# A change to a kernel

A Trainium2 kernel in raw Bass. Each change is traced through the code before it is run; then its result is given, and at the end why.

## The inputs

From the reference program:

~~~python
kernel_name = 'mk_macaron_d1_jaxref_r8_068b1b'
_drawn_inputs = setup_inputs
def setup_inputs(seed: int=0):
    np.random.seed(seed)
    _w = jnp.asarray
    def _L0_attn_setup():
        import jax, jax.numpy as jnp
        import numpy as np
        HEADS = 16
        PHI = (1.0 + np.sqrt(5.0)) / 2.0
        def phi_bias(L):
            pos = jnp.arange(L, dtype=jnp.float32) * PHI % 1.0
            dist = jnp.abs(pos[:, None] - pos[None, :])
            return jnp.log(jnp.exp(-dist) + 1e-08)
        key = jax.random.key(seed)
        k1, k2, k3, k4 = jax.random.split(key, 4)
        B, L, D = (2, 256, 128)
        x = jax.random.normal(k1, (B, L, D), dtype=jnp.float32)
        w_qkv = jax.random.normal(k2, (D, 3 * D), dtype=jnp.float32) * D ** (-0.5)
        w_proj = jax.random.normal(k3, (D, D), dtype=jnp.float32) * D ** (-0.5)
        b_proj = jax.random.normal(k4, (D,), dtype=jnp.float32) * 0.01
        return {'x': x, 'w_qkv': w_qkv, 'w_proj': w_proj, 'b_proj': b_proj}
    _L0_attn_in = _L0_attn_setup()
    def _L0_ffn_setup():
        import jax, jax.numpy as jnp
        import numpy as np
        DIM = 128
        HIDDEN = 512
        E = 8
        B, S = (2, 512)
        key = jax.random.key(seed)
        ks = jax.random.split(key, 8)
        sd = 1.0 / np.sqrt(DIM)
        sh = 1.0 / np.sqrt(HIDDEN)
        return {'x': jax.random.normal(ks[0], (B, S, DIM), dtype=jnp.float32), 'router_w': jax.random.uniform(ks[1], (DIM, E), jnp.float32, -sd, sd), 'router_b': jax.random.uniform(ks[2], (E,), jnp.float32, -sd, sd), 'w1': jax.random.uniform(ks[3], (E, DIM, 2 * HIDDEN), jnp.float32, -sd, sd), 'b1': jax.random.uniform(ks[4], (E, 2 * HIDDEN), jnp.float32, -sd, sd), 'w2': jax.random.uniform(ks[5], (E, HIDDEN, DIM), jnp.float32, -sh, sh), 'b2': jax.random.uniform(ks[6], (E, DIM), jnp.float32, -sh, sh)}
    _L0_ffn_in = _L0_ffn_setup()
    _d = {'L0_attn_x': _L0_attn_in['x'], 'L0_attn_w_qkv': _L0_attn_in['w_qkv'], 'L0_attn_w_proj': _L0_attn_in['w_proj'], 'L0_attn_b_proj': _L0_attn_in['b_proj'], 'L0_ffn_router_w': _L0_ffn_in['router_w'], 'L0_ffn_router_b': _L0_ffn_in['router_b'], 'L0_ffn_w1': _L0_ffn_in['w1'], 'L0_ffn_b1': _L0_ffn_in['b1'], 'L0_ffn_w2': _L0_ffn_in['w2'], 'L0_ffn_b2': _L0_ffn_in['b2']}
    _x0 = _d['L0_attn_x']
    _d['L0_attn_x'] = jax.random.normal(jax.random.fold_in(jax.random.key(seed), 1), (4, 1024, 128), dtype=_x0.dtype)
    del _x0
    return _d
def setup_inputs(seed=0):
    import zlib
    import numpy as np
    out = dict(_drawn_inputs(seed))
    spreads = {}
    factors = {'L0_attn_b_proj': 3.85, 'L0_ffn_b1': 3.219}
    for name, (base, spread) in spreads.items():
        noise = np.random.default_rng([zlib.crc32(name.encode()), seed]).standard_normal(out[name].shape)
        drawn = base * np.exp(spread * noise) if base else spread * noise
        out[name] = jnp.asarray(drawn.astype(out[name].dtype))
    for name, factor in factors.items():
        out[name] = (out[name] * factor).astype(out[name].dtype)
    return out
~~~

## The kernel

This version passes the check below. Parts that the changes do not touch are left out, as marked.

~~~python
from contextlib import ExitStack
import concourse.bass as bass
from concourse import mybir
P = 128
D = 128
B, L = 4, 1024
NTOK = B * L
NT = NTOK // P
HEADS, DH = 16, 8
NHEAD = B * HEADS
E, HID = 8, 512
ET = NT + E - 1
REGION = NTOK + P
SPARE = E - 1
ROW = 2 * D + 1
W1 = 2 * HID + 2 * HID // P
KT = L // P
HALF = 512
# ... lines 19 to 29 left out
SLOTSTEP = DH * DIMSTEP
BATCHSTEP = len(KSEQ) * SLOTSTEP
PBLK = L
LEAD = 3
XBUF = 4
# ... lines 35 to 37 left out
ACT = mybir.ActivationFunctionType
AX = mybir.AxisListType
F32 = mybir.dt.float32
BF16 = mybir.dt.bfloat16
I32 = mybir.dt.int32
C_ID, C_TRI, C_ONE, C_IOTA, C_BASE, C_CARRY, C_TOK, C_TILE = 0, 128, 256, 384, 392, 400, 440, 472
C_DIAG = C_TILE + ET
C_END = C_DIAG + KT * P
class Mem:
    def __init__(self, nc, ctx):
        self.nc, self.ctx = nc, ctx
    def sb(self, name, shape, dt=F32):
        return self.ctx.enter_context(self.nc.sbuf_tensor(name, shape, dt))
    def ps(self, name, shape, dt=F32):
        return self.ctx.enter_context(self.nc.psum_tensor(name, shape, dt))
    def sem(self, name):
        return self.ctx.enter_context(self.nc.semaphore(name))
def scatter_group(nc, pool, d, g, n):
    row = ROW
    for t in range(4 * n, 4 * n + 4):
        pool.indirect_dma_start(
            out=d.sorted[g.turn], out_offset=bass.IndirectOffsetOnAxis(ap=g.pos[:, t:t + 1], axis=0),
# ... lines 60 to 93 stand in the diff
    nc.vector.tensor_tensor_scan(p.end[:], g.const[0:1, C_ONE:C_ONE + E], p.pad[:], 0.0, ALU.mult, ALU.add)
    nc.vector.tensor_scalar(p.step[:], p.pad[:], -1.0, float(REGION), ALU.mult, ALU.add)
    dve.drain()
# ... lines 97 to 113 stand in the diff
        m = Mem(nc, ctx)
        def sem(name):
            return m.sem(f"s_{name}_first")
        def sb(name, shape, dt=F32):
            return m.sb(f"{name}_first", shape, dt)
# ... lines 119 to 124 left out
        s_var, s_std, s_xn, s_tp, s_xT, s_used = (
            sem(n) for n in ("var", "std", "xn", "tp", "xT", "used"))
        xn, xt = g.xn, g.xt
        s_src = [sem(f"src{n}") for n in range(groups)]
# ... lines 129 to 132 left out
        s_upto, s_rank, s_read, s_pos = sem("upto"), sem("rank"), sem("read"), sem("pos")
        plan = Plan(m, "first", psL[groups % 2])
        s_small = sem("small")
# ... lines 136 to 141 left out
        def _(sp):
            sp.dma_start(g.const[:, 0:C_DIAG], d.const[:, 0:C_DIAG]).then_inc(s_small, 16)
            sp.dma_start(g.wr[:], d.router_w).then_inc(s_small, 16)
            sp.dma_start(g.br[:], d.router_b.partition_broadcast(P)).then_inc(s_small, 16)
# ... lines 146 to 154 stand in the diff
            sp.dma_start(g.const[:, C_DIAG:], d.const[:, C_DIAG:]).then_inc(g.s_later, 16)
# ... lines 156 to 166 stand in the diff
            pool.wait_ge(g.s_put, 16 * NT)
        @block.vector
        def _(dve):
            def normalise(n):
                s = n % 2
                for j in range(4):
                    last = nc.vector.tensor_scalar(
                        xn[:, 4 * n + j, 0:D], xt[:, 4 * n + j, :],
                        mv[:, s, j, 0:1], rstd[:, s, j:j + 1], ALU.subtract, ALU.mult)
                last.then_inc(s_xn, 1)
# ... lines 177 to 240 left out
        def _(pe):
            pe.wait_ge(s_small, 3 * 16)
            def turn(n):
                s = n % 2
                pe.wait_ge(s_xn, n + 1)
                if n >= 2:
                    pe.wait_ge(s_xT, n - 1)
                for j in range(4):
                    last = nc.tensor.transpose(psT[s][:, j * D:(j + 1) * D], xn[:, 4 * n + j, 0:D], g.ident)
                last.then_inc(s_tp, 1)
            def use(n):
# ... lines 252 to 255 left out
                for j in range(4):
                    last = nc.tensor.matmul(psL[s][:, j * E:(j + 1) * E], xT[:, s, j * D:(j + 1) * D],
# ... lines 258 to 278 left out
        def _(act):
            for t in range(-2, groups + 1):
# ... lines 281 to 285 left out
                    nc.scalar.copy(xT[:, s, :], psT[s][:]).then_inc(s_xT, 1)
                n, s = t + 2, t % 2
# ... lines 288 to 294 stand in the diff
        m = Mem(nc, ctx)
        def banks(name):
# ... lines 297 to 304 left out
        s_src = [m.sem(f"s_src{n}_attend") for n in range(groups)]
        s_var, s_std, s_xn, s_tp, s_xT = (m.sem(f"s_{n}_attend") for n in ("var", "std", "xn", "tp", "xT"))
        s_prep, s_qk, s_vp, s_v = (m.sem(f"s_{n}_attend") for n in ("prep", "qk", "vp", "v"))
        s_hi, s_less1, s_mid, s_less2, s_lo = (
            m.sem(f"s_{n}_attend") for n in ("hi", "less1", "mid", "less2", "lo"))
# ... lines 310 to 317 left out
        def _(sp):
# ... lines 319 to 325 left out
            def store(n, z, slot, parts):
                hi = part[:, n % 2, z, 0, :]
                step = 0 if parts == "hh" else HALF
                src = bass.AP(tensor=hi.tensor, offset=hi.offset, ap=[list(hi.ap[0]), [step, len(parts)], [1, HALF]])
                to = bass.AP(tensor=d.qk.tensor,
                             offset=n // 2 * BATCHSTEP + slot * SLOTSTEP + z * L + n % 2 * HALF,
# ... lines 332 to 388 left out
            def project(n, z):
                s = n % 2
                if z == 0:
                    pe.wait_ge(s_xT, n + 1)
                if n >= 2:
                    pe.wait_ge(s_lo, 2 * n - 3 + z)
                nc.tensor.matmul(psQ[z][s][:], g.wqkv[:, z * D:(z + 1) * D], xT[:, s, :],
                                 start=True, stop=True).then_inc(s_qk, 1)
# ... lines 397 to 457 left out
def phase_experts(nc, d, g, tag):
    to = d.results[tag]
    with ExitStack() as ctx:
        m = Mem(nc, ctx)
        xs = m.sb(f"xs{tag}", [P, XBUF, ROW])
        xb = m.sb(f"xb{tag}", [P, XBUF, D])
        ids = m.sb(f"ids{tag}", [P, XBUF], I32)
# ... lines 465 to 469 left out
        warm = m.sb(f"warm{tag}", [1, 1])
# ... lines 471 to 474 left out
        S = {n: m.sem(f"s_{n}{tag}") for n in
             ("xt", "xsT", "w1s", "h", "sig", "hid", "id", "yp", "y", "go")}
# ... lines 477 to 522 left out
        def _(pe):
            pe.wait_ge(g.s_w, 48)
            def step(i, r, at, q):
                s = r % 2
                if live(at, 0):
                    pe.wait_ge(S["xsT"], i + 1)
                    pe.wait_ge(S["w1s"], i + 1)
                    for a, (ps, used) in enumerate(((psG[s], "sig"), (psA[s], "hid"))):
                        if later(at, 0, 2):
                            pe.wait_ge(S[used], i - 1)
                        for c in range(4):
                            lo = (1 - a) * HID + c * P
                            last = nc.tensor.matmul(ps[:, c * P:(c + 1) * P], w1s[:, s, lo:lo + P],
# ... lines 536 to 543 left out
                if live(at, 1):
# ... lines 545 to 548 left out
                    for c in range(4):
                        last = nc.tensor.matmul(psY[1 - s][:, 0:D], hid[:, 1 - s, c * P:(c + 1) * P],
# ... lines 551 to 555 left out
        def _(dve):
            dve.wait_ge(g.s_w, 48)
            nc.vector.tensor_scalar(g.b2, g.b2, 0.5, None, ALU.mult)
            dve.drain()
            def expert(i):
                return dve.value_load(g.eid[0:1, bass.ds(i, 1)], min_val=0, max_val=E - 1)
            def step(i, r, at, q):
                s = r % 2
                if live(at, -1):
                    e = expert(i + 1)
                    if later(at, -1, 2):
                        dve.wait_ge(S["h"], 2 * i)
                        dve.wait_ge(S["hid"], i)
                    nc.vector.tensor_copy(w1s[:, 1 - s, :], g.w1[:, bass.ds(e * W1, W1)])\
                        .then_inc(S["w1s"], 1)
                    dve.wait_ge(s_xs[(r + 1) % XBUF], 16 * (q + (r + 1) // XBUF + 1))
                    if later(at, -1, XBUF):
                        dve.wait_ge(s_st[1 - s], 16 * (2 * q + (r - 3) // 2 + 1))
                    nc.vector.tensor_tensor(xb[:, (r + 1) % XBUF, :], g.b2[:, bass.ds(e * D, D)],
                                            xs[:, (r + 1) % XBUF, D + 1:], ALU.add)
                    nc.vector.tensor_copy(ids[:, (r + 1) % XBUF:(r + 1) % XBUF + 1],
                                          xs[:, (r + 1) % XBUF, D:D + 1]).then_inc(S["id"], 1)
                if live(at, 1):
                    more = xb[:, (r + 3) % XBUF, :]
                    dve.drain()
                    dve.wait_ge(S["yp"], i)
                    if later(at, 1, 2):
                        dve.wait_ge(s_st[1 - s], 16 * (2 * q + (r - 3) // 2 + 1))
                    last = nc.vector.scalar_tensor_tensor(
                        out=y[:, 1 - s, :], in0=psY[1 - s][:, 0:D], scalar=0.5, in1=more,
                        op0=ALU.mult, op1=ALU.add)
                    last.then_inc(S["y"], 1)
                if live(at, 0):
                    if later(at, 0, 2):
                        dve.wait_ge(S["yp"], i - 1)
                    for c in range(4):
                        if c == 0:
                            dve.wait_ge(S["h"], 2 * i + 2)
                            dve.wait_ge(S["sig"], i + 1)
                        last = nc.vector.scalar_tensor_tensor(
# ... lines 596 to 601 left out
        def _(act):
            nc.scalar.activation(warm[:], g.const[0:1, 0:1], ACT.Sigmoid)
            def step(i, r, at, q):
                s = r % 2
                if live(at, 0):
# ... lines 607 to 609 left out
                    for c in range(4):
                        b = 2 * HID + 4 + c
                        last = nc.scalar.activation(sig[:, s, c * P:(c + 1) * P],
# ... lines 613 to 621 left out
def load_den(sp, d, g, b):
    sums = d.sums.rearrange("(b h) e t -> b h e t", h=HEADS)
    sp.dma_start(g.den[:, b % 2, :], sums[b, :, DH, :].rearrange("h (k q) -> h k q", q=P))\
        .then_inc(g.s_den_in[b], 16)
def load_num(sp, d, g, b):
    sums = d.sums.rearrange("(b h) e t -> b h e t", h=HEADS)
    sp.dma_start(g.num[:, b % 2, :], sums[b, :, 0:DH, :]).then_inc(g.s_num_in[b], 16)
def store_rec(sp, d, g, b):
    sp.wait_ge(g.s_rec, b + 1)
    to = bass.AP(tensor=d.rec.tensor, offset=b * (HEADS * L), ap=[[P, P], [1, P]])
    sp.dma_start(to, g.rec[:, b % 2, :]).then_inc(g.s_rec_out[b], 16)
def load_rec(sp, d, g, b):
    sp.wait_ge(g.s_rec_out[b], 16)
    each = bass.AP(tensor=d.rec.tensor, offset=b * (HEADS * L), ap=[[L, HEADS], [0, DH], [1, L]])
    sp.dma_start(g.each[:, b % 2, :], each).then_inc(g.s_each[b], 16)
def load_max_parts(sp, d, g, head, batch, b):
    at = head * (2 * L) + batch * (BATCHSTEP - DIMSTEP)
# ... lines 639 to 643 left out
    at = head * (2 * L) + batch * (BATCHSTEP - DIMSTEP)
# ... lines 645 to 648 left out
def phase_attention_last(nc, d, g):
    with ExitStack() as ctx:
# ... lines 651 to 661 left out
        psE = [m.ps(f"psE{s}", [P, HALF]) for s in range(3)]
        psV = m.ps("psV", [P, HALF])
        s_mr = [m.sem(f"s_mr{n}") for n in range(NBUF)]
        s_one = m.sem("s_one")
        s_s, s_max = m.sem("s_s"), m.sem("s_max")
        s_mp, s_mt = m.sem("s_mp"), m.sem("s_mt")
        s_t, s_exp = m.sem("s_t"), m.sem("s_exp")
        s_diag, s_vst = m.sem("s_diag"), m.sem("s_vst")
        s_pv, s_ev = m.sem("s_pv"), m.sem("s_ev")
        s_os = g.s_os
        groups = NT // 4
        xn, xt = g.xn, g.xt
        aT, xT = m.sb("aT", [P, 2, HALF]), m.sb("xT_last", [P, 2, HALF])
        stats, mv = m.sb("stats_last", [P, 2, 4, 6]), m.sb("mv_last", [P, 2, 4, 2])
        var, std, rstd, less = (m.sb(f"{n}_last", [P, 2, 4]) for n in ("var", "std", "rstd", "less"))
        half_var, root = m.sb("half_var", [P, 4]), m.sb("root", [P, 4])
        bits = m.sb("bits", [P, 4], I32)
# ... lines 679 to 685 stand in the diff
        s_used, s_upto, s_rank, s_read, s_pos = (
            m.sem(f"s_{n}_last") for n in ("used", "upto", "rank", "read", "pos"))
        plan = Plan(m, "last", psL[groups % 2])
        block = ctx.enter_context(nc.Block())
        N = NHEAD
        ORDER = [0, 4, 1, 5, 2, 6, 3, 7]
        TURN = 16 * NBUF
        BANK = [n % 3 for n in range(TURN - 1)] + [1]
# ... lines 694 to 708 left out
        def is_group(n):
            return 0 <= n < groups
        def batch(q, r, head):
            return (q + (r + head) // NBUF) // (HEADS // NBUF)
# ... lines 713 to 718 stand in the diff
                    load_parts(sp, d, g, i + 2, batch(q, r, 2), (r + 2) % NBUF)
                if r % 2 == 1 and live(at, -2):
                    s = (r - 3) // 2 % 2
                    sp.wait_ge(s_ev, 2 * q + (r - 1) // 2)
                    for side in range(2):
# ... lines 724 to 729 stand in the diff
                    for u in range(4):
                        sp.dma_start(qop[b][MAX0:TROWS, :].rearrange("a (t q) -> a t q", q=P)
                                     [:, :, 32 * u:32 * u + 32],
                                     mrow[(r + 1) % 2][32 * u:32 * u + 2 * KT, :]).then_inc(s_mr[b], 16)
# ... lines 734 to 748 stand in the diff
                    store_rec(sp, d, g, 2)
                    load_rec(sp, d, g, 1)
                    sp.wait_ge(s_aT, 2)
                    load_num(sp, d, g, 2)
# ... lines 753 to 771 stand in the diff
            pe.wait_ge(s_one, 5)
            def step(i, r, at, q):
                def weigh(kt):
                    b = r % NBUF
                    for half in range(2):
                        n = 2 * kt + half
                        turn = 16 * b + n
# ... lines 779 to 781 left out
                        if later(at, 0, 1) or n >= BANK_AGE[turn]:
                            pe.wait_ge(s_exp, 16 * i + n + 1 - BANK_AGE[turn])
                        for c in range(4):
                            lo = kt * P + 32 * c
                            last = nc.tensor.matmul(psE[BANK[turn]][32 * c:32 * c + 32, :],
# ... lines 787 to 790 left out
                def score(n):
# ... lines 792 to 796 left out
                    for half in range(2):
                        lo = 32 * (u + half)
                        last = nc.tensor.matmul(psS[n % 2][:, half, :],
# ... lines 800 to 802 left out
                def gather(p):
# ... lines 804 to 811 left out
                    for k in (2 * p, 2 * p + 1):
                        for c in range(4):
                            at_c = k * PBLK + c * QUART
                            last = nc.tensor.matmul(
# ... lines 816 to 831 left out
            def project(n):
                pe.wait_ge(s_aT, n + 1)
                if n >= 1:
                    pe.wait_ge(s_x, n)
                for j in range(4):
                    last = nc.tensor.matmul(psO[:, j * D:(j + 1) * D], aT[:, n % 2, j * D:(j + 1) * D],
                                            g.wproj[:], start=True, stop=True)
                last.then_inc(s_o, 1)
            def turn(n):
                pe.wait_ge(s_xn, n + 1)
                if n >= 1:
                    pe.wait_ge(s_xT, n)
                for j in range(4):
                    last = nc.tensor.transpose(psT[:, j * D:(j + 1) * D], xn[:, 4 * n + j, 0:D], g.ident)
                last.then_inc(s_tp, 1)
            def use(n):
# ... lines 848 to 851 left out
                for j in range(4):
                    last = nc.tensor.matmul(psL[s][:, j * E:(j + 1) * E], xT[:, s, j * D:(j + 1) * D],
                                            g.wr[:], start=True, stop=True)
                last.then_inc(s_used, 1)
            def rank(n):
# ... lines 857 to 864 left out
                if n == groups - 1:
                    nc.tensor.matmul(psL[1 - s][:, 0:E], g.const[:, C_ONE:C_ONE + P], upto[:, s, :, 4],
                                     start=True, stop=True).then_inc(plan.s_cnt, 1)
            def between(at, p):
                if (at, p) == (N - 2, 0):
                    project(0)
                if (at, p) == (N - 2, 2):
                    project(1)
# ... lines 873 to 897 stand in the diff
            for s in range(2):
                nc.vector.memset(vst[s][:, :, DH:VW], 1.0).then_inc(s_one, 1)
            for s in range(2):
                nc.vector.memset(mpart[s][:, 2:4, :], 0.0).then_inc(s_one, 1)
            def step(i, r, at, q):
# ... lines 903 to 919 left out
            def reciprocals(b):
                dve.wait_ge(g.s_den_in[b], 16)
                if b >= 2:
                    dve.wait_ge(g.s_rec_out[b - 2], 16)
                nc.vector.reciprocal(g.rec[:, b % 2, :], g.den[:, b % 2, :]).then_inc(g.s_rec, 1)
            def divide(n):
# ... lines 926 to 936 stand in the diff
                    xt[:, 4 * n:4 * n + 4, :], psO.rearrange("p (j d) -> p j d", d=D),
                    xt[:, 4 * n:4 * n + 4, :], ALU.add).then_inc(s_x, 1)
            def normalise(n):
                s = n % 2
                for j in range(4):
                    last = nc.vector.tensor_scalar(
                        xn[:, 4 * n + j, 0:D], xt[:, 4 * n + j, :],
                        mv[:, s, j, 0:1], rstd[:, s, j:j + 1], ALU.subtract, ALU.mult)
                last.then_inc(s_xn, 1)
            def inverse_root(s):
                nc.vector.tensor_scalar(bits[:], var[:, s, :].bitcast(I32), 1, None, ALU.logical_shift_right)
                nc.vector.tensor_scalar(half_var[:], var[:, s, :], -0.5, None, ALU.mult)
                dve.drain()
# ... lines 950 to 966 left out
            for t in range(-2, groups + 1):
                turned, fresh, ahead = t + 1, t + 2, t + 3
# ... lines 969 to 973 left out
                if choose:
                    dve.wait_ge(s_used, t + 1)
                    nc.vector.tensor_tensor(
                        logit[:, s], psL[s][:, 0:4 * E].rearrange("p (j e) -> p j e", e=E),
                        g.br[:].unsqueeze(1).to_broadcast([P, 4, E]), ALU.add)
                dve.drain()
                if choose:
                    nc.vector.tensor_reduce(best[:, s], logit[:, s], AX.X, ALU.max)
# ... lines 982 to 987 stand in the diff
                if is_group(fresh):
                    for j in range(4):
                        nc.vector.bn_stats(stats[:, s, j, :], xt[:, 4 * fresh + j, :])
                if place:
                    dve.wait_ge(s_rank, t)
                    nc.vector.tensor_tensor(row[:, o], hot[:, o, :, 1:5].rearrange("p e j -> p j e"),
                                            psL[o][:, 4 * E:8 * E].rearrange("p (j e) -> p j e", e=E),
                                            ALU.mult).then_inc(s_read, 1)
                dve.drain()
# ... lines 997 to 1003 left out
                dve.drain()
# ... lines 1005 to 1009 left out
                if choose:
                    nc.vector.tensor_reduce(pick[:, s], eq[:, s], AX.X, ALU.min)
                    dve.drain()
                    nc.vector.tensor_tensor(hot[:, s, :, 1:5].rearrange("p e j -> p j e"), iota,
                                            pick[:, s].unsqueeze(2).to_broadcast([P, 4, E]), ALU.is_equal)
                    nc.vector.tensor_copy(hot[:, s, :, 0], upto[:, o, :, 4] if t else
                                          g.const[:, C_BASE:C_BASE + E])
                    dve.drain()
                    nc.vector.tensor_tensor_scan(
# ... lines 1019 to 1028 stand in the diff
                elif is_group(fresh):
                    dve.wait_ge(s_std, fresh + 1 - LEAD)
                    nc.vector.reciprocal(rstd[:, s, :], std[:, s, :])
                    dve.drain()
# ... lines 1033 to 1037 left out
        def _(act):
            def step(i, r, at, q):
                for n in range(16):
# ... lines 1041 to 1048 left out
                    if n == 0 and r % 2 == 1 and live(at, -2):
                        act.wait_ge(s_pv, i - 1)
                        s = (r - 3) // 2 % 2
                        if later(at, -3, 4):
                            act.wait_ge(s_os[s], 32 * (q + (r - 3) // 4))
# ... lines 1054 to 1061 left out
                nc.scalar.copy(xT[:, s, :], psT).then_inc(s_xT, 1)
            def between(at, p):
                if (at, p) == (N - 2, 3):
# ... lines 1065 to 1072 stand in the diff
                for j in range(4):
                    last = nc.scalar.activation(xn[:, 4 * n + j, 0:D], xt[:, 4 * n + j, :], ACT.Identity,
                                                bias=less[:, s, j:j + 1], scale=rstd[:, s, j:j + 1])
                last.then_inc(s_xn, 1)
            steps(act, step, -1, 66)
            for n in range(LEAD, groups):
                act.wait_ge(s_var, n + 1)
# ... lines 1080 to 1086 stand in the diff
            nc.gpsimd.memset(none[:], 0.0)
            x = g.xt
            nc.gpsimd.tensor_tensor(x, x, g.bproj[:].unsqueeze(1).to_broadcast([P, NT, D]), ALU.add)
            pool.drain()
            diag = g.const[:, C_DIAG:C_DIAG + KT * P].rearrange("p (k q) -> p k q", q=P)
            def step(i, r, at, q):
                if live(at, 1):
# ... lines 1094 to 1097 left out
                    if later(at, 0, 2):
                        pool.wait_ge(s_pv, i - 1)
                    nc.gpsimd.tensor_tensor(mp[:, 0, :], nm[:], none[:], ALU.add)
                    pool.drain()
                    nc.gpsimd.tensor_tensor(mp[:, 1, :], nm[:], mp[:, 0, :], ALU.subtract).then_inc(s_mp, 1)
                if live(at, 0):
                    if not live(at, 1):
                        pool.wait_ge(s_pv, i - 1)
                    nc.gpsimd.tensor_copy(
                        vst[r % 2][:, :, 0:DH].unsqueeze(1),
                        g.v[:, bass.ds(i, 1), :, :]).then_inc(s_vst, 1)
                    for h in range(2):
                        pool.wait_ge(s_exp, 16 * i + 8 * (h + 1))
                        dst = diag_blocks(prob[r % 2], h)
                        nc.gpsimd.tensor_tensor(dst, dst, diag[:, 4 * h:4 * h + 4, :],
                                                ALU.mult).then_inc(s_diag, 1)
            def diag_blocks(pr, h):
                full = pr[:, 0:P]
# ... lines 1116 to 1121 stand in the diff
            pool.wait_ge(g.s_put, 16 * NT)
class Names:
    pass
# ... lines 1125 to 1131 stand in the diff
    d.results = {"a": d.y, "b": out}
    d.sums = nc.dram_tensor("weighted_sums", (NHEAD, 32, L), F32, kind="Internal").ap()
    d.rec = nc.dram_tensor("reciprocals", (B, HEADS, L), F32, kind="Internal").ap()
    d.qk = nc.dram_tensor("qk_parts", (B, len(KSEQ), DH, HEADS, 2, L), BF16, kind="Internal").ap()
    with ExitStack() as ctx:
        m = Mem(nc, ctx)
        g.rows = m.sb("rows", [P, NT * ROW])
        g.xn = g.rows[:].rearrange("p (t r) -> p t r", r=ROW)
        g.xt = g.xn[:, :, D + 1:]
        g.const = m.sb("const", [P, C_END])
        g.ident = g.const[:, C_ID:C_ID + P]
        g.wr = m.sb("wr", [P, E])
        g.br = m.sb("br", [P, E])
# ... lines 1145 to 1151 stand in the diff
        def experts(tag):
            g.s_w, g.s_put = m.sem(f"s_w{tag}"), m.sem(f"s_put{tag}")
            g.turn = tag
        with ExitStack() as ectx:
            em = Mem(nc, ectx)
            g.w1, g.w2 = em.sb("w1a", [P, E * W1])[:], em.sb("w2a", [P, E * HID])[:]
            g.b2 = em.sb("b2a", [P, E * D])[:]
# ... lines 1159 to 1162 left out
        with ExitStack() as actx:
            am = Mem(nc, actx)
            g.num, g.den = am.sb("num", [P, 2, L]), am.sb("den", [P, 2, P])
            g.each, g.rec = am.sb("each", [P, 2, L]), am.sb("rec", [P, 2, P])
            g.s_num_in, g.s_den_in, g.s_rec_out, g.s_each = (
                [am.sem(f"s_{n}{b}") for b in range(B)] for n in ("num_in", "den_in", "rec_out", "each"))
            g.s_rec = am.sem("s_rec")
# ... lines 1170 to 1184 left out
def kernel(L0_attn_x, L0_attn_w_qkv, L0_attn_w_proj, L0_attn_b_proj, L0_ffn_router_w, L0_ffn_router_b,
# ... lines 1186 to 1193 left out
    order = np.argsort(pos, kind="stable")
# ... lines 1195 to 1201 left out
    qbias = np.zeros((6, KT, L), bf16)
    kbias = np.zeros((6 * KT + 2, L), bf16)
    for t in range(KT):
        sign = np.where(tile <= t, np.float32(1), np.float32(-1))
        for a, part in enumerate(parts(p)):
            qbias[a, t] = (sign * part.astype(np.float32)).astype(bf16)
            qbias[3 + a, t] = (-sign).astype(bf16)
            kbias[a * KT + t] = (tile == t).astype(bf16)
            kbias[(3 + a) * KT + t] = np.where(tile == t, part.astype(np.float32), np.float32(0)).astype(bf16)
    kbias[6 * KT:] = np.ones((2, L), bf16)
    const = np.zeros((P, C_END), np.float32)
# ... lines 1213 to 1218 stand in the diff
        pt = p[t * P:(t + 1) * P].astype(np.float64)
        const[:, C_DIAG + t * P:C_DIAG + (t + 1) * P] = np.exp(-2.0 * np.maximum(0.0, pt[None, :] - pt[:, None]))
    const[:, C_IOTA:C_IOTA + E] = np.arange(E) - E
    const[0, C_BASE:C_BASE + E] = np.arange(E) * REGION
    const[:, C_CARRY:C_CARRY + 5 * E] = np.tile([0.0, 1.0, 1.0, 1.0, 1.0], E)
    const[:, C_TOK:C_TOK + NT] = np.arange(P)[:, None] * NT + np.arange(NT)
    const[:, C_TILE:C_TILE + ET] = np.arange(ET) * P
    w_qkv = np.asarray(L0_attn_w_qkv).copy()
    by_dim = w_qkv[:, :2 * D].reshape(D, 2, HEADS, DH).transpose(0, 1, 3, 2)
    w_qkv[:, :2 * D] = by_dim.reshape(D, 2 * D)
    def tiled(a):
        return np.ascontiguousarray(a.reshape(NT, P, D).transpose(1, 0, 2)).reshape(P, NT * D)
    arrays = {
        "x": tiled(np.asarray(L0_attn_x)[:, order, :]),
        "w_qkv": w_qkv, "w_proj": np.asarray(L0_attn_w_proj),
        "b_proj": np.asarray(L0_attn_b_proj),
        "router_w": np.asarray(L0_ffn_router_w), "router_b": np.asarray(L0_ffn_router_b),
        "w1": np.concatenate([np.asarray(L0_ffn_w1).transpose(1, 0, 2),
                              np.asarray(L0_ffn_b1).reshape(E, 2 * HID // P, P).transpose(2, 0, 1)],
                             axis=2).reshape(P, E * W1),
# ... lines 1239 to 1245 stand in the diff
    nc = bacc.Bacc("TRN2", target_bir_lowering=False, num_devices=1)
    ins = [nc.dram_tensor(n, a.shape, mybir.dt.from_np(a.dtype), kind="ExternalInput").ap()
           for n, a in arrays.items()]
    out = nc.dram_tensor("out_x", (NTOK, D), F32, kind="ExternalOutput").ap()
# ... lines 1250 to 1255 left out
~~~

## The check

Each version is built for the chip and then run in the instruction-level simulator with its race detector on. The run must end, and the outputs must be finite and agree with the reference within bounds. A version can fail by a data race, a semaphore race, a deadlock, NaN or inf, wrong values, a read of memory that it has not written, or a refusal by the build. The simulator fills memory that was never written with NaN and refuses most reads of bytes that still belong to an earlier tile.

## Change 1, to the kernel above

~~~diff
--- before.py
+++ after.py
@@ -60,34 +60,34 @@
             in_=g.rows[:, t * row:(t + 1) * row], in_offset=None).then_inc(g.s_put, 16)
 class Plan:
     def __init__(self, m, tag, counts):
-        self.cnt, self.pad, self.end, self.step = (
-            m.sb(f"{n}_{tag}", [1, E]) for n in ("cnt", "pad", "end", "step"))
-        self.whole, self.padrow = m.sb(f"whole_{tag}", [1, E], I32), m.sb(f"padrow_{tag}", [1, E], I32)
-        self.before = m.sb(f"before_{tag}", [1, ET, E])
-        self.eidf, self.rows = m.sb(f"eidf_{tag}", [1, ET]), m.sb(f"rows_{tag}", [1, ET])
-        self.s_cnt, self.s_padrow = m.sem(f"s_cnt_{tag}"), m.sem(f"s_padrow_{tag}")
-        self.s_pad = [m.sem(f"s_pad{n}_{tag}") for n in range(2)]
+        self.cnt, self.pad, self.end, self.step, self.top, self.gap = (
+            m.sb(f"{n}_{tag}", [1, E]) for n in ("cnt", "pad", "end", "step", "top", "gap"))
+        self.whole = m.sb(f"whole_{tag}", [1, E], I32)
+        self.before, self.below = m.sb(f"before_{tag}", [1, ET, E]), m.sb(f"below_{tag}", [1, ET, E])
+        self.eidf, self.rows, self.limit = (m.sb(f"{n}_{tag}", [1, ET]) for n in ("eidf", "rows", "limit"))
+        self.s_cnt = m.sem(f"s_cnt_{tag}")
         self.counts = counts
-def plan_padding(eng, d, g, p, experts):
-    done = p.s_pad[experts[0] != 0]
-    eng.wait_ge(p.s_padrow, 1)
-    for e in experts:
-        r = eng.value_load(p.padrow[0:1, e:e + 1], min_val=e * REGION, max_val=e * REGION + NTOK)
-        eng.dma_start(d.sorted[g.turn][bass.ds(r, P), :], d.padding[e * P:(e + 1) * P, :])\
-            .then_inc(done, 16)
-    eng.wait_ge(done, 16 * len(experts))
+def fill_padding(sp, d, turn, done):
+    to = bass.AP(tensor=d.sorted[turn].tensor, offset=0, ap=[[ROW, P], [REGION * ROW, E], [1, ROW]])
+    rows = bass.AP(tensor=d.padding.tensor, offset=0, ap=[[ROW, P], [P * ROW, E], [1, ROW]])
+    sp.dma_start(to, rows).then_inc(done, 16)
+    sp.dma_start(d.sorted[turn][E * REGION:, :], d.padding[E * P:, :]).then_inc(done, 16)
 def plan_tiles(nc, dve, g, p):
     tile_row = g.const[0:1, C_TILE:C_TILE + ET]
+    base = g.const[0:1, C_BASE:C_BASE + E]
     dve.wait_ge(p.s_cnt, 1)
-    nc.vector.tensor_copy(p.padrow[:], p.counts[0:1, 0:E]).then_inc(p.s_padrow, 1)
-    nc.vector.tensor_tensor(p.cnt[:], p.counts[0:1, 0:E], g.const[0:1, C_BASE:C_BASE + E], ALU.subtract)
+    nc.vector.tensor_tensor(p.cnt[:], p.counts[0:1, 0:E], base, ALU.subtract)
     dve.drain()
     nc.vector.tensor_scalar(p.pad[:], p.cnt[:], float(P - 1), None, ALU.add)
+    nc.vector.tensor_scalar(p.top[:], p.cnt[:], -float(P), 0.0, ALU.add, ALU.max)
     dve.drain()
     nc.vector.tensor_copy(p.whole[:], p.pad[:])
+    nc.vector.tensor_tensor(p.gap[:, 0:E - 1], p.top[:, 1:E], p.top[:, 0:E - 1], ALU.subtract)
+    nc.vector.tensor_scalar(p.gap[:, E - 1:E], p.top[:, E - 1:E], -1.0, float(REGION), ALU.mult, ALU.add)
     dve.drain()
     nc.vector.tensor_scalar(p.whole[:], p.whole[:], 7, 7, ALU.logical_shift_right,
                             ALU.logical_shift_left)
+    nc.vector.tensor_scalar(p.gap[:], p.gap[:], float(REGION), None, ALU.add)
     dve.drain()
     nc.vector.tensor_copy(p.pad[:], p.whole[:])
     dve.drain()
@@ -97,17 +97,20 @@
     nc.vector.tensor_tensor(p.before[:], p.end[:].unsqueeze(1).to_broadcast([1, ET, E]),
                             tile_row.unsqueeze(2).to_broadcast([1, ET, E]), ALU.is_le)
     dve.drain()
+    nc.vector.tensor_tensor(p.below[:], p.before[:], p.gap[:].unsqueeze(1).to_broadcast([1, ET, E]), ALU.mult)
     nc.vector.tensor_reduce(p.eidf[:], p.before[:], AX.X, ALU.add)
     dve.drain()
     nc.vector.tensor_tensor(p.before[:], p.before[:], p.step[:].unsqueeze(1).to_broadcast([1, ET, E]),
                             ALU.mult)
+    nc.vector.tensor_reduce(p.limit[:], p.below[:], AX.X, ALU.add)
     nc.vector.tensor_scalar(g.eid[:], p.eidf[:], float(E - 1), None, ALU.min)
     dve.drain()
     nc.vector.tensor_reduce(p.rows[:], p.before[:], AX.X, ALU.add)
+    nc.vector.tensor_scalar(p.limit[:], p.limit[:], p.top[:, 0:1], None, ALU.add)
     dve.drain()
     nc.vector.tensor_tensor(p.rows[:], p.rows[:], tile_row, ALU.add)
     dve.drain()
-    nc.vector.tensor_copy(g.trow[:], p.rows[:])
+    nc.vector.tensor_tensor(g.trow[:], p.rows[:], p.limit[:], ALU.min)
 def phase_first(nc, d, g):
     groups = NT // 4
     with ExitStack() as ctx:
@@ -146,9 +149,7 @@
             for n in range(groups):
                 sp.dma_start(xt[:, 4 * n:4 * n + 4, :], d.x[:, cols(n)].rearrange("p (j d) -> p j d", d=D))\
                     .then_inc(s_src[n], 16)
-            for turn in "ab":
-                sp.dma_start(d.sorted[turn][E * REGION:, :], d.padding[E * P:, :])\
-                    .then_inc(g.s_spare, 16)
+            fill_padding(sp, d, "a", g.s_filled["a"])
             sp.dma_start(g.w1, d.w1).then_inc(g.s_w, 16)
             sp.dma_start(g.w2, d.w2).then_inc(g.s_w, 16)
             sp.dma_start(g.b2, d.b2.partition_broadcast(P)).then_inc(g.s_w, 16)
@@ -156,11 +157,10 @@
             sp.dma_start(g.wqkv[:], d.w_qkv).then_inc(g.s_later, 16)
             sp.dma_start(g.wproj[:], d.w_proj).then_inc(g.s_later, 16)
             sp.dma_start(g.bproj[:], d.b_proj.partition_broadcast(P)).then_inc(g.s_later, 16)
-            sp.wait_ge(g.s_spare, 32)
             sp.wait_ge(g.s_later, 64)
-            plan_padding(sp, d, g, plan, range(E // 2))
         @block.gpsimd
         def _(pool):
+            pool.wait_ge(g.s_filled["a"], 32)
             for t in range(groups):
                 pool.wait_ge(s_pos, t + 1)
                 scatter_group(nc, pool, d, g, t)
@@ -288,7 +288,6 @@
                 if live(n):
                     act.wait_ge(s_var, n + 1)
                     nc.scalar.activation(std[:, s, :], var[:, s, :], ACT.Sqrt).then_inc(s_std, 1)
-            plan_padding(act, d, g, plan, range(E // 2, E))
 def phase_attend(nc, d, g):
     groups = NT // 4
     with ExitStack() as ctx:
@@ -679,7 +678,11 @@
         logit, eq, row = (m.sb(f"{n}_last", [P, 2, 4, E]) for n in ("logit", "eq", "row"))
         hot, upto = m.sb("hot_last", [P, 2, E, 5]), m.sb("upto_last", [P, 2, E, 5])
         best, pick, posf = (m.sb(f"{n}_last", [P, 2, 4]) for n in ("best", "pick", "posf"))
+        pickhead = g.const[:, C_DIAG:C_DIAG + KT * P]
         psO, psT = psS[0][:, 0, :], psS[0][:, 1, :]
+        psD = psE[0:2]
+        s_pick, s_spread = m.sem("s_pick"), m.sem("s_spread")
+        warm = m.sb("warm_last", [1, 1])
         psL = [psS[1][:, n, :] for n in range(2)]
         s_aT, s_o, s_x, s_var, s_std, s_rs, s_xn, s_tp, s_xT = (
             m.sem(f"s_{n}_last") for n in ("aT", "o", "x", "var", "std", "rs", "xn", "tp", "xT"))
@@ -713,6 +716,12 @@
         @block.sync
         def _(sp):
             def step(i, r, at, q):
+                if at == N - 4:
+                    for s in range(2):
+                        sp.wait_ge(s_os[s], 32 * (3 * HEADS // 4))
+                    for b in range(2):
+                        load_den(sp, d, g, b)
+                        load_num(sp, d, g, b)
                 if live(at, 2) and later(at, 0, 0):
                     if later(at, 2, NBUF):
                         sp.wait_ge(s_t, 16 * (i - 1))
@@ -724,6 +733,9 @@
                         to = bass.AP(tensor=d.sums.tensor, offset=(i - 3 + side) * (32 * L),
                                      ap=[[QUART, 4], [L, 32], [1, QUART]])
                         sp.dma_start(to, osum[s][:, side * QUART:(side + 1) * QUART]).then_inc(s_os[s], 16)
+                if at == N - 3:
+                    store_rec(sp, d, g, 0)
+                    load_den(sp, d, g, 2)
                 if live(at, 1):
                     b = (r + 1) % NBUF
                     sp.wait_ge(s_mt, i + 2)
@@ -734,15 +746,7 @@
                 if live(at, 4) and later(at, 0, 0):
                     sp.wait_ge(s_s, 8 * (i + 1))
                     load_max_parts(sp, d, g, i + 4, batch(q, r, 4), r % NBUF)
-                if at == N - 4:
-                    for s in range(2):
-                        sp.wait_ge(s_os[s], 32 * (3 * HEADS // 4))
-                    for b in range(2):
-                        load_den(sp, d, g, b)
-                        load_num(sp, d, g, b)
                 if at == N - 3:
-                    store_rec(sp, d, g, 0)
-                    load_den(sp, d, g, 2)
                     load_rec(sp, d, g, 0)
                 if at == N - 2:
                     store_rec(sp, d, g, 1)
@@ -753,19 +757,18 @@
                     load_rec(sp, d, g, 2)
             for s in range(2):
                 sp.wait_ge(g.s_out[s], 16 * STORES * (NT // 8))
+            fill_padding(sp, d, "b", g.s_filled["b"])
             steps(sp, step, -3, N + 2)
+            sp.wait_ge(s_diag, 2 * N)
+            sp.dma_start(pickhead, d.pickhead).then_inc(s_pick, 16)
             for s in range(2):
                 sp.wait_ge(s_os[s], 16 * (N // 2))
             load_den(sp, d, g, 3)
             sp.wait_ge(s_aT, 4)
             load_num(sp, d, g, 3)
-            store_rec(sp, d, g, 3)
-            load_rec(sp, d, g, 3)
-            sp.wait_ge(s_pv, N)
             sp.dma_start(g.w1, d.w1).then_inc(g.s_w, 16)
             sp.dma_start(g.w2, d.w2).then_inc(g.s_w, 16)
             sp.dma_start(g.b2, d.b2.partition_broadcast(P)).then_inc(g.s_w, 16)
-            plan_padding(sp, d, g, plan, range(E // 2))
         @block.tensor
         def _(pe):
             pe.wait_ge(s_init, 16 * 2 * NBUF)
@@ -873,25 +876,39 @@
                 if (at, p) == (N - 2, 3):
                     turn(0)
                 if (at, p) == (N - 1, 0):
+                    project(2)
                     use(0)
-                    project(2)
                 if (at, p) == (N - 1, 1):
                     turn(1)
                 if (at, p) == (N - 1, 2):
+                    project(3)
                     use(1)
                     rank(0)
-                    project(3)
-                if (at, p) == (N - 1, 3):
+                if (at, p) == (N, 1):
                     turn(2)
+            def spread(n):
+                s = n % 2
+                if n == groups - 2:
+                    pe.wait_ge(g.s_rec, B)
+                    pe.wait_ge(s_pick, 16)
+                    pe.wait_ge(s_exp, 16 * N)
+                for j in range(4):
+                    k = 4 * s + j
+                    last = nc.tensor.matmul(psD[s][:, j * P:(j + 1) * P], pickhead[:, k * P:(k + 1) * P],
+                                            g.rec[:, (B - 1) % 2, :], start=True, stop=True)
+                last.then_inc(s_spread, 1)
             steps(pe, step, -2, N + 1)
             for t in range(1, groups):
+                if is_group(t + 1) and t + 1 >= LEAD:
+                    turn(t + 1)
+                if t == 3:
+                    spread(groups - 2)
+                    spread(groups - 1)
+                if is_group(t + 3):
+                    project(t + 3)
                 if is_group(t + 1):
-                    if t + 1 >= LEAD:
-                        turn(t + 1)
                     use(t + 1)
                 rank(t)
-                if is_group(t + 3):
-                    project(t + 3)
         @block.vector
         def _(dve):
             nc.vector.memset(psV[:], 0.0).then_inc(s_one, 1)
@@ -926,11 +943,15 @@
                 b, c = n // 2, slice(n % 2 * HALF, (n % 2 + 1) * HALF)
                 if n % 2 == 0:
                     dve.wait_ge(g.s_num_in[b], 16)
-                    dve.wait_ge(g.s_each[b], 16)
                 if n >= 2:
                     dve.wait_ge(s_o, n - 1)
-                nc.vector.tensor_tensor(aT[:, n % 2, :], g.num[:, b % 2, c], g.each[:, b % 2, c],
-                                        ALU.mult).then_inc(s_aT, 1)
+                if b < B - 1:
+                    dve.wait_ge(g.s_each[b], 16)
+                    each = g.each[:, b % 2, c]
+                else:
+                    dve.wait_ge(s_spread, n % 2 + 1)
+                    each = psD[n % 2][:]
+                nc.vector.tensor_tensor(aT[:, n % 2, :], g.num[:, b % 2, c], each, ALU.mult).then_inc(s_aT, 1)
             def new_x(n):
                 dve.wait_ge(s_o, n + 1)
                 nc.vector.tensor_tensor(
@@ -982,6 +1003,8 @@
                 if is_group(fresh):
                     new_x(fresh)
                 dve.drain()
+                if is_group(ahead):
+                    divide(ahead)
                 if choose:
                     nc.vector.tensor_tensor(eq[:, s], logit[:, s],
                                             best[:, s].unsqueeze(2).to_broadcast([P, 4, E]), ALU.is_equal)
@@ -1019,10 +1042,8 @@
                         upto[:, s].rearrange("p e j -> p (e j)"), g.const[:, C_CARRY:C_CARRY + 5 * E],
                         hot[:, s].rearrange("p e j -> p (e j)"), 0.0, ALU.mult, ALU.add)\
                         .then_inc(s_upto, 1)
-                if ahead == 6:
-                    reciprocals(3)
-                if is_group(ahead):
-                    divide(ahead)
+                if ahead == groups - 3:
+                    reciprocals(B - 1)
                 if is_group(fresh) and fresh < LEAD:
                     dve.drain()
                     inverse_root(s)
@@ -1065,8 +1086,9 @@
                     turned(0)
                 if (at, p) == (N - 1, 1):
                     turned(1)
-                if (at, p) == (N - 1, 3):
+                if (at, p) == (N, 3):
                     turned(2)
+                    nc.scalar.activation(warm[:], g.const[0:1, 0:1], ACT.Sqrt)
             def normalise(n):
                 s = n % 2
                 act.wait_ge(s_rs, n + 1 - LEAD)
@@ -1080,7 +1102,6 @@
                 nc.scalar.activation(std[:, n % 2, :], var[:, n % 2, :], ACT.Sqrt).then_inc(s_std, 1)
                 normalise(n)
                 turned(n)
-            plan_padding(act, d, g, plan, range(E // 2, E))
         @block.gpsimd
         def _(pool):
             pool.wait_ge(s_one, 5)
@@ -1116,6 +1137,7 @@
                 return bass.AP(tensor=full.tensor, offset=full.offset + 4 * h * (PBLK + P),
                                ap=[list(full.ap[0]), [PBLK + P, 4], [1, P]])
             steps(pool, step, -1, 64)
+            pool.wait_ge(g.s_filled["b"], 32)
             for t in range(groups):
                 pool.wait_ge(s_pos, t + 1)
                 scatter_group(nc, pool, d, g, t)
@@ -1125,7 +1147,7 @@
 def build(nc, ins, out):
     d, g = Names(), Names()
     d.x, d.w_qkv, d.w_proj, d.b_proj, d.router_w, d.router_b = ins[0:6]
-    d.w1, d.w2, d.b2, d.const, d.padding, d.qbias, d.kbias = ins[6:13]
+    d.w1, d.w2, d.b2, d.const, d.padding, d.pickhead, d.qbias, d.kbias = ins[6:14]
     d.sorted = {turn: nc.dram_tensor(f"sorted_{turn}", (E * REGION + SPARE * P, ROW), F32,
                                      kind="Internal").ap() for turn in "ab"}
     d.y = nc.dram_tensor("results", (NTOK, D), F32, kind="Internal").ap()
@@ -1145,7 +1167,8 @@
         g.wqkv = m.sb("wqkv", [P, 3 * D])
         g.wproj = m.sb("wproj", [P, D])
         g.bproj = m.sb("bproj", [P, D])
-        g.s_spare, g.s_later = m.sem("s_spare"), m.sem("s_later")
+        g.s_later = m.sem("s_later")
+        g.s_filled = {turn: m.sem(f"s_filled_{turn}") for turn in "ab"}
         g.pos = m.sb("pos", [P, NT], I32)
         g.eid = m.sb("eid", [1, ET], I32)
         g.trow = m.sb("trow", [1, ET], I32)
@@ -1213,6 +1236,10 @@
     const[:, C_ID:C_ID + P] = np.eye(P)
     const[:, C_TRI:C_TRI + P] = np.triu(np.ones((P, P)), 1)
     const[:, C_ONE:C_ONE + P] = 1.0
+    pickhead = np.zeros((HEADS, KT, KT, HEADS, DH), np.float32)
+    for h in range(HEADS):
+        for k in range(KT):
+            pickhead[h, k, k, h] = 1.0
     padding = np.zeros(((E + SPARE) * P, ROW), np.float32)
     padding[:, D] = NTOK + np.arange((E + SPARE) * P)
     for t in range(KT):
@@ -1239,7 +1266,7 @@
         "w2": np.ascontiguousarray(np.asarray(L0_ffn_w2).reshape(E, HID // P, P, D).transpose(2, 0, 1, 3))
                 .reshape(P, E * HID),
         "b2": np.asarray(L0_ffn_b2).reshape(E * D),
-        "const": const, "padding": padding,
+        "const": const, "padding": padding, "pickhead": pickhead.reshape(P, KT * P),
         "qbias": qbias.reshape(6 * KT, L), "kbias": kbias,
     }
     arrays = {f"in_{n}": np.ascontiguousarray(a) for n, a in arrays.items()}
~~~

### Trace

1. Hunks in order.
- `Plan`: adds `top`, `gap`, `below`, `limit`; drops `padrow`, `s_padrow`, `s_pad`.
- `plan_padding` becomes `fill_padding`: two static DMAs into `d.sorted[turn]`.
- `plan_tiles`: clamps `g.trow` by `limit`.
- First phase: SP fills "a" on `s_filled["a"]`, pool waits 32; `s_spare` and both `plan_padding` calls go.
- Last phase: new `pickhead` (over the `C_DIAG` columns), `psD = psE[0:2]`, `s_pick`, `s_spread`, `warm`.
- SP step: the `N - 4` block and part of the `N - 3` block (`store_rec(0)`, `load_den(2)`) move earlier.
- SP tail: fill "b", `pickhead` load; `store_rec(3)`, `load_rec(3)`, `sp.wait_ge(s_pv, N)` go.
- PE: reordering, new `spread`.
- DVE: `divide` reads `psD` for b = 3 and moves earlier; `reciprocals(3)` moves to `ahead == 5`.
- ACT: `turned(2)` moves to (N, 3); `Sqrt` warm-up.
- Pool waits `s_filled["b"]`; host adds `pickhead`.

2. Padding against the scatter. `REGION` = 4224. The fill writes rows e·4224..+127 and the 896 spare rows from 33792. Two DMAs give 32, and pool waits `s_filled` ≥ 32 before any scatter, so the overwrite of those rows is ordered. For "a", that wait also replaces `s_spare`. Pad rows survive only above `cnt` when `cnt` < 128.

3. The clamp. Take cnt = [500, 520, ...]: top = [372, 392], pad = [512, 640], end0 = 512. Tile 3: rows 384, limit 372, so it reads rows 372..499, all scattered. Tile 4: rows = 512 + (4224 − 512) = 4224; limit = 372 + (392 − 372 + 4224) = 4616, the base plus top1. Spare tiles: limit telescopes to 7·4224 + 4224 + 4224 = 38016, above every spare row, so rows wins. Never-written rows are not read.

4. Consequence of the clamp: tile 2 covers rows 256..383 and tile 3 covers 372..499, so 12 tokens are stored twice into the results by two tiles, with equal values. Is the write ordered? `s_st[1 - s]` alternates by tile parity and the printed waits concern the tile two back, so adjacent stores look unordered. The store lines (477 to 522) are left out; this remains a possible DRAM write-write race.

5. `plan_tiles` neighbours on DVE: `top` is written one drain before `gap` reads it; the two `gap` writes are disjoint and drained before the `+ REGION`; `below` reads `before` after a drain, and `before` is overwritten after the next; `limit` has a drain between each step. All operands are SBUF on partition 0.

6. `pickhead` load. `sp.wait_ge(s_diag, 2 * N)`: pool increments `s_diag` twice per head on the instruction that reads `diag`, so 128 covers the last read. `spread(6)` waits `s_pick` ≥ 16. Closed.

7. `spread`. `rec` has partition (h, k) and column q. `pickhead[(h,k'), k·128 + (h',d)]` is 1 for h = h', k' = k, so out[(h,d), q] = rec[(h,k), q]; k = 4s + j matches the half `c` in `divide`. Each output is 128 fp32 columns with `start=True`; cleared bits leave earlier columns' data. `s_exp` ≥ 16·64 covers ACT's last read of `psE`; `s_rec` ≥ 4 covers the reciprocal. `divide(6)` waits `s_spread` ≥ 1 and reads psE[0] while `spread(7)` writes psE[1], another bank; one PSUM input per DVE instruction. `reciprocals(3)` waits `s_rec_out[1]` before overwriting slot 1.

8. Tail order, PE against DVE. PE t = 3: turn(4), spread(6), spread(7), project(6), use(4). `spread(6)` needs `reciprocals(3)`, at the end of DVE t = 2, which needs use(2), new_x(4), divide(5), rank(1): PE t ≤ 2 work, all earlier. turn(4) needs `s_rs` from DVE t = 2. project(4) at PE t = 1 precedes use(2) and needs divide(4) in DVE t = 1, after use(1) and new_x(3), both earlier; PE turn(2) at (N, 1) needs normalise(2) from the start of DVE t = 1. No cycle appears, given hooks at `at == N`; ACT runs `steps(act, step, -1, 66)` and PE runs to N + 1, and the calls of `between` are left out.

9. Moved `N - 4` block. At = 60: `s_os[s]` ≥ 32·12 = 384. Stores occur at odd steps, each adding 32, heads i − 3 and i − 2. Heads up to 47 are stored at i = 49. The waits are long met; moving the block to the top changes nothing.

10. Moved part of the `N - 3` block. `store_rec(0)` waits `s_rec` ≥ 1 at = 61, now before `sp.wait_ge(s_mt, i + 2)` and the `mrow` DMAs for head 62. If DVE reaches `reciprocals(0)` only after work needing those DMAs, SP hangs. The DVE hook (903 to 919) is left out, so this stays open.

11. Removed wait `sp.wait_ge(s_pv, N)` before the loads of `g.w1`, `g.w2`, `g.b2`. The first weights `w1a` live in `ectx`, which closes before `actx`. In the last phase the weights are loaded only after attention, and previously only after the last PV matmul, which suggests that they reuse attention buffers such as `prob`; the definition (1170 to 1184) is left out. w1 is 8·1032·4 = 33024 bytes per partition.

12. What still precedes those loads on SP? `s_diag` ≥ 128, `s_os[s]` ≥ 16·32 = 512, `s_aT` ≥ 4. Does 512 cover all heads? 64 heads make 32 pairs, 16 per slot, each 32: 512 is the full count. Each store waits `s_ev` for ACT's evacuation, which waits `act.wait_ge(s_pv, i - 1)`. The last store is at i = 65 (heads 62, 63), evacuation after `s_pv` ≥ 64 = N. So the removed wait is implied through `s_os`.

13. The removed `store_rec(3)` and `load_rec(3)` carried more: `s_rec` ≥ 4 and `s_rec_out[3]`. In the old order `reciprocals(3)` came at `ahead == 6`, after divide(5), so the weight loads followed all reads of `num` and `each` slot 0 up to divide(5). Now only `s_aT` ≥ 4 (divide(3)) precedes them. This matters only if the weights overlay `num`, `each`, `den` or `rec`; the old code still read `num` slot 1 and `each` slot 1 in divide(6), (7) after the loads, so a whole overlay of those is excluded by use, and `den`, `rec` (1024 bytes each) are too small.

14. Removed `plan_padding` also ended SP's and ACT's queues with waits on their own DMAs only; the weights are awaited by `g.s_w` ≥ 48. `fill_padding("b")` writes DRAM that nothing touched earlier.

15. `psS` banks. `psT` = psS[0] half 1, `psO` half 0, `psL` in psS[1]. project(2) before use(0), project(3) before use(1): each keeps its own waits (`s_aT`, `s_x`). project(2) needs divide(2) in DVE t = −1, which has no use() wait. project(3) needs divide(3) in t = 0, after use(0), earlier on PE, and `s_x` ≥ 3 from the same trip. divide(n) waits `s_o` ≥ n − 1 before reusing `aT`. The `s_each` wait now applies on odd n too, harmlessly. `warm` is written once, from `const` loaded in the first phase.

16. Weighing. No printed line gives a certain fault. The strongest possible one is the doubled result store of step 4, new with the clamp and present for almost any counts: adjacent tiles write the same DRAM rows on semaphores of opposite parity, with no printed ordering. Those rows are chosen by data through `ids`, and whether that is flagged is not settled by the printed code. Next is the hang of step 10. The riskiest fully visible access, the early weight load, is closed by `sp.wait_ge(s_os[s], 16 * (N // 2))`. The forecast is a pass, with a data race as the likeliest failure.

Verdict before the run: it passes the check (chance of passing: 57 in 100).

### Result

The version failed with a data race.

~~~text
RaceCondition: Single-core race (core 0)
WRITE(results) without proper synchronization with prior op WRITE(results) that updates s_sta0 to 48, but this WRITE only waited on s_sta0 >= 32. Both are SDMA packets (numbered per (queue, engine) ring, over the whole run, in the order their producers registered them): prior is packet #36 on SWDGE queue 0 (qPoolDynamic) engine 0; current is packet #37 on SWDGE queue 0 (qPoolDynamic) engine 0: same ring (engine 0), but no packet from #36 up to (not including) #37 carries DMB or WB, and a bit on the later packet itself orders nothing before it. Remedy: DMB or WB on the earlier packet (or one be [cut]
Prior Instruction I-941 :  PL DMACopy out=[dt.float32@results_set:[[128, 4096], [1, 128]]] in=[dt.float32@ya_set:[[256, 128], [1, 128]], dt.int32@idsa_set:[[4, 128], [1, 1]], R[Pool_val_4095_939]] queue=qPoolDynamic mode=Copy oob_is_err=False cce_op=AluOpType.bypass single_packet=False ant_dge_precooked=False  update:S[s_sta0]+=16
Current Instruction I-948 :  PL DMACopy out=[dt.float32@results_set:[[128, 4096], [1, 128]]] in=[dt.float32@ya_set+128:[[256, 128], [1, 128]], dt.int32@idsa_set+1:[[4, 128], [1, 1]], R[Pool_val_4095_946]] queue=qPoolDynamic mode=Copy oob_is_err=False cce_op=AluOpType.bypass single_packet=False ant_dge_precooked=False  update:S[s_sta1]+=16
~~~

## Trying a fix

Step 4 found this: clamped adjacent tiles store the same `results` rows. `s_sta0` reaching 48 is tile 4 (prior I-941); tile 5 (current I-948), on `s_sta1`, knows only 32. Each `y` must be released after the preceding tile's store; the printed `dve` step can supply that for both tags.

~~~diff
--- before.py
+++ after.py
@@ -579,4 +579,6 @@
                     dve.drain()
                     dve.wait_ge(S["yp"], i)
+                    if later(at, 0, 2):
+                        dve.wait_ge(s_st[s], 16 * (2 * q + r // 2))
                     if later(at, 1, 2):
                         dve.wait_ge(s_st[1 - s], 16 * (2 * q + (r - 3) // 2 + 1))
~~~

For tile i - 1 the new wait covers tile i - 2's store; at i = 6 it asks `s_sta0` for 48. `S["y"]` then likely carries that order to the store on `pool`. That earlier store needs only the previous `y`, so no cycle shows, though the pool's order is left out. The count adds no memory. Remaining risks are the unseen helpers, the moved attention blocks and early weight loads, which the first race may have hidden. Chance of passing: 72 in 100.

The patched version passed the check.

The pass confirms that awaiting the preceding tile's store cures the fault for the check, for both tags; it was not run on a chip. It over-orders: all adjacent tiles' stores lose their overlap, shared rows or not. "Each `y` must be released after" names one way: dropping the doubled rows would also do. "Needs only the previous `y`" is false: that store also reads `ids`. The carrying wait on `pool` was guessed from left-out lines.

## Why change 1 failed

The rule is in the Trainium skill, "DMA: Bandwidth & Descriptors": one ring does not order two DMAs' writes, the awaited completion semaphore does. Before the change `plan_padding` filled each expert's tail with ids from `NTOK` up, so tiles were disjoint and shared no stored row.

Both stores are plain copies of one token's result from one expert, so either order should be right on a chip (not run).

On a chip. Only the checker objects to this; by the code and the pages no harm to the result on a chip follows (not run).

The trace in hindsight. Step 4 found the fault and its count holds (256..383 against 372..499, 12 rows). Step 16 ranked it first among the possible faults and still forecast a pass: "whether that is flagged is not settled by the printed code". The check lists a data race as a failure, and two unordered writes of the same DRAM rows are one.

The overlap occurs whenever an expert's count exceeds 128 and is no multiple of it. Working the printed `s_st[1 - s]` waits up to tile 5's `y` gives 16 and 32 on the odd semaphore (tiles 1 and 3) and 16 and 32 on the even one (tiles 0 and 2), never tile 4. Step 4's "two back" fits the `y` wait only; the `ids` wait is four back. The kernel before the change had no shared rows to order, so its pass did not clear this pair.

The hang suspected in step 10 did not occur in the patched version, which leaves those lines as the change made them.

Three smaller statements are false but harmless. Step 1's "SP tail: fill "b"" misplaces that call: `fill_padding(sp, d, "b", g.s_filled["b"])` stands before `steps(sp, step, -3, N + 2)`. Step 5's "All operands are SBUF" overlooks `p.counts`, which is `psL` in PSUM, the single PSUM input of its instruction. Step 14's "waits on their own DMAs only" overlooks `eng.wait_ge(p.s_padrow, 1)`, a wait on DVE.

To carry over. When a change makes tiles overlap so that rows are processed twice, follow the duplicates to the scatter: two DMAs writing the same bytes must be ordered, for instance by awaiting the first one's full completion count before the second is issued, or one copy dropped. The check asks for this even when the values are equal.
